# A change to a kernel

A Trainium2 kernel in Tile. Each change is traced through the code before it is run; then its result is given, and at the end why.

## The inputs

From the reference program:

~~~python
kernel_name = 'mk_flamingo_gated_d1_seqx_r2_ee6b0b'
~~~

The reference program's inputs, by name, type and shape:

~~~text
x: float32 [32, 100, 512]
ctx_1024: float32 [32, 722, 512]
mask_BxS2_bk1: bool [32, 722]
g_xattn: float32 [1]
g_ffn: float32 [1]
L0_xattn_W: float32 [512, 512]
L0_xattn_final_v: float32 [1, 512]
L0_ffn_clip_x: float32 [1]
L0_ffn_clip_down: float32 [1]
L0_ffn_w_gate: float32 [1408, 512]
L0_ffn_w_up: float32 [1408, 512]
L0_ffn_w_down: float32 [512, 1408]
~~~

## The kernel

This version passes the check below.

~~~python
import math
from contextlib import ExitStack
from functools import partial
import concourse.bass as bass
import concourse.tile as tile
from concourse import mybir
from concourse.masks import make_identity
from concourse._compat import with_exitstack
F32 = mybir.dt.float32
F32R = mybir.dt.float32r
BF16 = mybir.dt.bfloat16
I32 = mybir.dt.int32
U8 = mybir.dt.uint8
AF = mybir.ActivationFunctionType
ALU = mybir.AluOpType
AX = mybir.AxisListType
PSUM = bass.MemoryType.PSUM
P = 128
B, S, D = 32, 100, 512
S2 = 722
NL = 4
FF = 1408
NFC = D // P
NIC = FF // P
GB = 4
NG = B // GB
NP = B // 2
TB = GB * S
NT = B * S
NTT = NT // P
LN_EPS = 1e-5
QMAX = 127.0
MAGIC = 12582912.0
MASKED = -1e30
def _plan():
    order = [r for g in range(NG) for r in (g, B // 2 - 1 - g, B // 2 + g, B - 1 - g)]
    caps = []
    for r in order:
        u = (B - r) / (B + 1)
        c = S2 // 4 * (u + 0.75 * math.sqrt(u * (1.0 - u) / (B + 2))) + 1.0
        caps.append(min(S2 // 4, 2 * math.ceil(c / 2)))
    return order, caps
ORDER, CAPS = _plan()
NKG = [sum(CAPS[g * GB : (g + 1) * GB]) for g in range(NG)]
KMAX = max(CAPS)
NX = 16
def first_key(i):
    return sum(CAPS[i // GB * GB : i])
class Common:
    def __init__(self, nc, **kw):
        self.nc = nc
        self.__dict__.update(kw)
    def ln_stats(self, pool, src, mv, b):
        nc = self.nc
        st = pool.tile([S, nc.vector.BN_STATS_DIM], F32, tag="bnst", name=f"bnst{b}")
        nc.vector.bn_stats(st, src)
        nc.vector.bn_aggr(mv[:, b, :], st)
    def ln_rstd(self, mv, rstd, b0, n):
        nc, sl = self.nc, slice(b0, b0 + n)
        nc.gpsimd.tensor_scalar(rstd[:, sl], mv[:, sl, 1], LN_EPS, 1.0, ALU.add, ALU.mult)
        nc.gpsimd.tensor_tensor(rstd[:, sl], rstd[:, sl], self.nhalf[:, :n], ALU.pow)
    def ln_apply(self, dst, src, mv, rstd, b):
        self.nc.vector.tensor_scalar(dst, src, mv[:, b, 0:1], rstd[:, b : b + 1], ALU.subtract, ALU.mult)
    def weight_tile(self, pool, ps, src, row0, width, scale_col, dst):
        nc = self.nc
        pieces = [(c, min(D, width - c)) for c in range(0, width, D)]
        name = f"{dst.name}_{row0}"
        ws, wqs, inv = {}, {}, {}
        def load(k):
            c, n = pieces[k]
            ws[k] = pool.tile([P, n], F32, tag="wnat", bufs=4, name=f"wn_{name}_{c}")
            nc.sync.dma_start(out=ws[k], in_=src[row0 : row0 + P, c : c + n])
        def scale():
            big = pool.tile([P, len(pieces)], F32, tag="wbig", name=f"wb_{name}")
            for k in range(len(pieces)):
                nc.vector.tensor_reduce(big[:, k : k + 1], ws[k], AX.X, ALU.max, apply_absolute_value=True)
            if len(pieces) > 1:
                nc.vector.tensor_reduce(big[:, 0:1], big, AX.X, ALU.max)
            nc.vector.tensor_scalar_mul(scale_col, big[:, 0:1], 1.0 / QMAX)
            inv[0] = pool.tile([P, 1], F32, tag="winv", name=f"wi_{name}")
            nc.vector.reciprocal(inv[0], scale_col)
        def quantise(k):
            c, n = pieces[k]
            w = ws.pop(k)
            wqs[k] = pool.tile([P, n], BF16, tag="wq", bufs=4, name=f"wq_{name}_{c}")
            nc.gpsimd.tensor_scalar(w, w, inv[0], MAGIC, ALU.mult, ALU.add)
            nc.gpsimd.tensor_scalar(wqs[k], w, -MAGIC, 1.0, ALU.add, ALU.mult)
        def transpose(k):
            c0, m = pieces[k][0] // P, pieces[k][1] // P
            wq = wqs.pop(k)
            tp = ps.tile([P, m, P], BF16, tag="misc", name=f"wtp_{name}_{c0}")
            for c in range(m):
                nc.tensor.transpose(tp[:, c, :], wq[:, c * P : (c + 1) * P], self.identb)
            nc.scalar.copy(dst[:, c0 : c0 + m, row0 : row0 + P], tp)
        return load, scale, [(partial(quantise, k), partial(transpose, k)) for k in range(len(pieces))]
    def x2_prep(self, pool, ps, xn, i):
        nc = self.nc
        tp = ps.tile([P, NFC, S], F32, tag="misc", name=f"x2tp{i}")
        for c in range(NFC):
            nc.tensor.transpose(tp[:, c, :], xn[:, c * P : (c + 1) * P], self.ident[:S, :S])
        t = pool.tile([P, NFC * S], F32, tag="xs2", name=f"xs2_{i}")
        tp = tp.rearrange("p c s -> p (c s)")
        nc.scalar.copy(t, tp)
        nc.vector.tensor_reduce(self.amax[:, i : i + 1], tp, AX.X, ALU.max, apply_absolute_value=True)
        return lambda: nc.sync.dma_start(out=self.xn2_dram[bass.ds(self.batch(i), 1)].rearrange("o p n -> p (o n)"), in_=t)
    def weight_work(self):
        c = self
        work = [(c.w_gate, i * P, D, c.sg[:, i : i + 1], c.wgT) for i in range(NIC)]
        work += [(c.w_up, i * P, D, c.su[:, i : i + 1], c.wuT) for i in range(NIC)]
        work += [(c.w_down, i * P, FF, c.sd[:, i : i + 1], c.wdT) for i in range(NFC)]
        return work
def general_attention(tc, cm):
    nc = tc.nc
    KC = (S2 + P - 1) // P
    KLAST = S2 - (KC - 1) * P
    NFULL = (KC - 1) * P
    HALVES = ((0, 362), (362, 360))
    with ExitStack() as es:
        p2 = es.enter_context(tc.tile_pool(name="gp2", bufs=2))
        ps_k = es.enter_context(tc.tile_pool(name="gps_k", bufs=2, space=PSUM))
        ps_1 = es.enter_context(tc.tile_pool(name="gps_1", bufs=1, space=PSUM))
        wT = p2.tile([P, NFC, D], F32, name="wT", bufs=1)
        nc.sync.dma_start(out=wT, in_=cm.w_t.rearrange("(c p) h -> p c h", p=P))
        ctxT, vnat, msk, qT, kT, prob, pv, sums = ({} for _ in range(8))
        xr = cm.xr
        def load_x(g):
            for i in range(g * GB, (g + 1) * GB):
                cm.load_x(i)
        def load_ctx(b):
            v = cm.batch(b)
            c = p2.tile([P, S2 * NFC], F32, tag="ctxT", name=f"gctxT{b}")
            nc.sync.dma_start(out=c, in_=cm.ctx_t[bass.ds(v, 1)].rearrange("o p n -> p (o n)"))
            m = p2.tile([S, S2], U8, tag="mask", name=f"gmask{b}")
            nc.sync.dma_start(out=m, in_=cm.mask[bass.ds(v, 1), :].to_broadcast([S, S2]))
            t = p2.tile([P, KC, D], F32, tag="vnat", name=f"gvnat{b}")
            nc.sync.dma_start(out=t[:, : KC - 1, :],
                              in_=cm.ctx_nat[bass.ds(v, 1), :NFULL, :].rearrange("o (c p) d -> p (o c) d", p=P))
            nc.sync.dma_start(out=t[:KLAST, KC - 1, :],
                              in_=cm.ctx_nat[bass.ds(v, 1), NFULL:, :].rearrange("o p d -> p (o d)"))
            ctxT[b], msk[b], vnat[b] = c.rearrange("p (k c e) -> p k c e", c=NFC, e=2), m, t
        def ln1(g):
            for j in range(GB):
                cm.ln_stats(p2, xr[g * GB + j], cm.mv1, g * GB + j)
            cm.ln_rstd(cm.mv1, cm.rstd1, g * GB, GB)
        def ln2(g):
            cm.ln_rstd(cm.mv2, cm.rstd2, g * GB, GB)
            for j in range(GB):
                b = g * GB + j
                cm.ln_apply(xr[b], xr[b], cm.mv2, cm.rstd2, b)
                cm.x2_prep(p2, ps_1, xr[b], b)()
        def q_pair(pr):
            xnT = p2.tile([P, NFC, 2 * S], F32, tag="xnT", name=f"gxnT{pr}", bufs=1)
            for j in range(2):
                b = 2 * pr + j
                xn = p2.tile([S, D], F32, tag="xn", name=f"gxn{b}")
                cm.ln_apply(xn, xr[b], cm.mv1, cm.rstd1, b)
                tp = ps_1.tile([P, NFC, S], F32, tag="misc", name=f"gxtp{b}")
                for c in range(NFC):
                    nc.tensor.transpose(tp[:, c, :], xn[:, c * P : (c + 1) * P], cm.ident[:S, :S])
                nc.scalar.copy(xnT[:, :, j * S : (j + 1) * S], tp)
            q = p2.tile([P, NL, 2 * S], F32, tag="qT", name=f"gqT{pr}")
            for lp in range(NL // 2):
                qp = ps_1.tile([P, 2, 2 * S], F32, tag="misc", name=f"gqp{pr}_{lp}")
                for k in range(2):
                    l = 2 * lp + k
                    for c in range(NFC):
                        nc.tensor.matmul(qp[:, k, :], wT[:, c, l * P : (l + 1) * P], xnT[:, c, :],
                                         start=(c == 0), stop=(c == NFC - 1))
                for k in range(2):
                    l = 2 * lp + k
                    nc.vector.tensor_scalar(q[:, l, :], qp[:, k, :], 0.0, cm.fv[:, l : l + 1], ALU.max, ALU.mult)
            qT[pr] = q
        def k_proj(b, l):
            k = p2.tile([P, S2], F32, tag="kT", name=f"gkT{b}_{l}", bufs=3)
            for k0, n in HALVES:
                kp = ps_k.tile([P, n], F32, tag="kp", name=f"gkp{b}_{l}_{k0}")
                for c in range(NFC):
                    nc.tensor.matmul(kp, wT[:, c, l * P : (l + 1) * P],
                                     ctxT[b][:, k0 // 2 : (k0 + n) // 2, c, :],
                                     start=(c == 0), stop=(c == NFC - 1))
                if k0 == 0:
                    nc.scalar.activation(k[:, :n], kp, AF.Relu)
                else:
                    nc.vector.tensor_scalar_max(k[:, k0:], kp, 0.0)
            kT[b, l] = k
        def scores(b, l):
            k, pr = kT.pop((b, l)), b // 2
            sp = ps_1.tile([S, 2, 512], F32, tag="sc", name=f"gsc{b}_{l}")
            e = p2.tile([S, S2], F32, tag="prob", name=f"gprob{b}_{l}", bufs=3)
            for a, (k0, n) in enumerate(HALVES):
                nc.tensor.matmul(sp[:, a, :n], qT[pr][:, l, (b % 2) * S : (b % 2 + 1) * S], k[:, k0 : k0 + n],
                                 start=True, stop=True)
            for a, (k0, n) in enumerate(HALVES):
                nc.vector.scalar_tensor_tensor(e[:, k0 : k0 + n], msk[b][:, k0 : k0 + n], MASKED, sp[:, a, :n],
                                               ALU.mult, ALU.add)
            nmax = p2.tile([S, 1], F32, tag="nmax", name=f"gnmax{b}_{l}")
            nc.vector.tensor_reduce(nmax, e, AX.X, ALU.max, negate=True)
            if l == 0:
                sums[b] = p2.tile([S, NL], F32, tag="sums", name=f"gsums{b}")
            nc.scalar.activation(e, e, AF.Exp, bias=nmax, accum_out=sums[b][:, l : l + 1])
            prob[b, l] = e
        def prob_t(b, l):
            e = prob.pop((b, l))
            tp = ps_1.tile([P, 2, 512], F32, tag="pT", name=f"gpT{b}_{l}")
            eT = p2.tile([P, KC, S], F32, tag="eT", name=f"geT{b}_{l}")
            for c in range(KC - 1):
                nc.tensor.transpose(tp[:, 0, c * S : (c + 1) * S], e[:, c * P : (c + 1) * P], cm.ident[:S, :S])
            nc.tensor.transpose(tp[:KLAST, 1, :S], e[:, (KC - 1) * P :], cm.ident[:S, :S])
            nc.vector.tensor_copy(eT[:, : KC - 1, :].rearrange("p c s -> p (c s)"), tp[:, 0, : (KC - 1) * S])
            nc.scalar.copy(eT[:KLAST, KC - 1, :], tp[:KLAST, 1, :S])
            return eT
        def attend(b, l, eT):
            if l == 0:
                pv[b] = ps_1.tile([S, D], F32, tag="pv", name=f"gpv{b}")
            cols = slice(l * P, (l + 1) * P)
            for c in range(KC):
                kc = P if c < KC - 1 else KLAST
                nc.tensor.matmul(pv[b][:, cols], eT[:kc, c, :], vnat[b][:kc, c, cols],
                                 start=(c == 0), stop=(c == KC - 1))
            if l == NL - 1:
                r = p2.tile([S, NL], F32, tag="r", name=f"gr{b}")
                nc.vector.reciprocal(r, sums.pop(b))
                nc.vector.tensor_scalar_mul(r, r, cm.tanh_x[:S])
                for ll in range(NL):
                    cols = slice(ll * P, (ll + 1) * P)
                    nc.vector.scalar_tensor_tensor(xr[b][:, cols], pv[b][:, cols], r[:, ll : ll + 1], xr[b][:, cols],
                                                   ALU.mult, ALU.add)
                nc.sync.dma_start(out=cm.x2_dram[bass.ds(cm.batch(b), 1)].rearrange("o s d -> s (o d)"), in_=xr[b])
                cm.ln_stats(p2, xr[b], cm.mv2, b)
        weights = cm.weight_work()
        load_ctx(0)
        load_x(1)
        load_ctx(1)
        ln1(0)
        ln1(1)
        steps = [(b, l) for b in range(B) for l in range(NL)]
        n = len(steps)
        for i in range(n + 2):
            if i < n:
                b, l = steps[i]
                k_proj(b, l)
                if i == 0:
                    q_pair(0)
            eT = prob_t(*steps[i - 2]) if i >= 2 else None
            if 1 <= i <= n:
                scores(*steps[i - 1])
            if i >= 2:
                pb, pl = steps[i - 2]
                attend(pb, pl, eT)
                if pl == NL - 1:
                    if pb + 2 < B:
                        load_ctx(pb + 2)
                    if pb % GB == GB - 1:
                        g = pb // GB
                        ln2(g)
                        if g + 2 < NG:
                            load_x(g + 2)
                            ln1(g + 2)
            if i < n:
                if b % 2 == 1 and l == 1 and b // 2 + 1 < B // 2:
                    q_pair(b // 2 + 1)
                elif weights and b >= 2:
                    load, scale, parts = cm.weight_tile(p2, ps_1, *weights.pop(0))
                    for k in range(len(parts)):
                        load(k)
                    scale()
                    for part in parts:
                        for step in part:
                            step()
        assert not weights
def short_attention(tc, cm):
    nc = tc.nc
    with ExitStack() as es:
        p2 = es.enter_context(tc.tile_pool(name="w2", bufs=2))
        ps = es.enter_context(tc.tile_pool(name="wps", bufs=2, space=PSUM))
        nmask = p2.tile([B, KMAX], BF16, name="nmask", bufs=1)
        cH, cL, xn1, xT, qT, kT, val, prob, xn2, store, bias = ({} for _ in range(11))
        xr = cm.xr
        def load_ctx(g):
            for i in range(g * GB, (g + 1) * GB):
                cm.load_ctx(i)
        def load_v(i):
            v, val[i] = cm.batch(i), []
            for c in range(chunks(i)):
                t = p2.tile([P, D], F32, tag="v", name=f"v{i}_{c}", bufs=11)
                k0 = S2 - (chunks(i) - c) * P
                nc.sync.dma_start(out=t, in_=cm.ctx_nat[bass.ds(v, 1), k0 : k0 + P, :].rearrange("o p d -> p (o d)"))
                val[i].append(t)
        def chunks(i):
            return (CAPS[i] + P - 1) // P
        def split_ctx(g, each=False):
            cH[g] = p2.tile([P, NFC, NKG[g]], F32R, tag="cH", name=f"cH{g}", bufs=1)
            cL[g] = p2.tile([P, NFC, NKG[g]], F32R, tag="cL", name=f"cL{g}", bufs=1)
            pieces = [(first_key(i), CAPS[i]) for i in range(g * GB, (g + 1) * GB)] if each else [(0, NKG[g])]
            for k0, n in pieces:
                r = cm.raw[:, k0 * NFC : (k0 + n) * NFC].rearrange("p (k c e) -> p c k e", c=NFC, e=2)
                H, L = (t[g][:, :, k0 : k0 + n].rearrange("p c (k e) -> p c k e", e=2) for t in (cH, cL))
                nc.scalar.copy(H, r)
                nc.vector.tensor_tensor(L, r, H.bitcast(F32), ALU.subtract)
        def normalise(dst, src, mv, rstd, i):
            nb = p2.tile([S, 1], F32, tag="nb", name=f"nb_{dst.name}", bufs=3)
            nc.vector.scalar_tensor_tensor(nb, mv[:, i, 0:1], -1.0, rstd[:, i : i + 1], ALU.mult, ALU.mult)
            nc.scalar.activation(dst, src, AF.Identity, bias=nb, scale=rstd[:, i : i + 1])
        def ln1(i, n):
            for k in range(i, i + n):
                cm.ln_stats(p2, xr[k], cm.mv1, k)
            cm.ln_rstd(cm.mv1, cm.rstd1, i, n)
        def x_apply(i):
            xn1[i] = p2.tile([S, D], F32, tag="xn", name=f"xn{i}")
            normalise(xn1[i], xr[i], cm.mv1, cm.rstd1, i)
        def x_prep(i):
            g, j = i // GB, i % GB
            if j == 0:
                xT[g] = tuple(p2.tile([P, NFC, TB], F32R, tag=f"xT{n}", name=f"xT{n}{g}", bufs=1) for n in "HL")
            xn = xn1.pop(i)
            tp = ps.tile([P, NFC, S], F32, tag="misc", name=f"xtp{i}")
            for c in range(NFC):
                nc.tensor.transpose(tp[:, c, :], xn[:, c * P : (c + 1) * P], cm.ident[:S, :S])
            H, L = (t[:, :, j * S : (j + 1) * S] for t in xT[g])
            nc.scalar.copy(H, tp)
            nc.vector.tensor_tensor(L, tp, H.bitcast(F32), ALU.subtract)
        def project(dst, l, H, L):
            cols = slice(l * P, (l + 1) * P)
            terms = [(w, t, c) for w, t in ((cm.wH, H), (cm.wL, H), (cm.wH, L)) for c in range(NFC)]
            for n, (w, t, c) in enumerate(terms):
                nc.tensor.matmul(dst, w[:, c, cols], t[:, c, :], start=(n == 0), stop=(n == len(terms) - 1))
        def q_proj(g, l):
            if l == 0:
                qT[g] = p2.tile([P, NL, TB], F32, tag="qT", name=f"qT{g}")
            qp = ps.tile([P, TB], F32, tag="kp", name=f"qp{g}_{l}")
            project(qp, l, *xT[g])
            nc.vector.tensor_scalar(qT[g][:, l, :], qp, 0.0, cm.fv[:, l : l + 1], ALU.max, ALU.mult)
        def k_proj(g, l):
            if l == 0:
                kT[g] = p2.tile([P, NL, NKG[g]], F32, tag="kT", name=f"kT{g}")
            kp = ps.tile([P, NKG[g]], F32, tag="kp", name=f"kp{g}_{l}")
            project(kp, l, cH[g], cL[g])
            nc.scalar.activation(kT[g][:, l, :], kp, AF.Relu)
        units = [(i, h0, NL // chunks(i)) for i in range(B) for h0 in range(0, NL, NL // chunks(i))]
        of_group = [[n for n, u in enumerate(units) if u[0] // GB == g] for g in range(NG)]
        def scores(n):
            i, h0, nh = units[n]
            g, j, c = i // GB, i % GB, CAPS[i]
            w, k0 = chunks(i) * P, first_key(i)
            sp = ps.tile([S, nh, w], F32, tag="sc", name=f"sc{n}")
            nc.tensor.matmul(sp[:, :, :c], cm.pick[:, i : i + 1].to_broadcast([B, S]),
                             nmask[:, KMAX - c :].rearrange("b (o k) -> b o k", o=1).to_broadcast([B, nh, c]),
                             start=True, stop=False)
            for h in range(nh):
                nc.tensor.matmul(sp[:, h, :c], qT[g][:, h0 + h, j * S : (j + 1) * S], kT[g][:, h0 + h, k0 : k0 + c],
                                 start=False, stop=(h == nh - 1))
            e = p2.tile([S, nh, w], F32, tag="e", name=f"e{n}", bufs=3)
            if c < w:
                nc.gpsimd.memset(e[:, :, : w - c], 0.0)
            nmax = p2.tile([S, nh], F32, tag="nmax", name=f"nmax{n}")
            nc.vector.tensor_reduce(nmax, sp[:, :, :c], AX.X, ALU.max, negate=True)
            sums = p2.tile([S, nh], F32, tag="sums", name=f"sums{n}", bufs=3)
            for h in range(nh):
                nc.scalar.activation(e[:, h, w - c :], sp[:, h, :c], AF.Exp, bias=nmax[:, h : h + 1],
                                     accum_out=sums[:, h : h + 1])
            prob[n] = e, sums
        def prob_t(n):
            e, sums = prob[n]
            e = e.rearrange("s h k -> s (h k)")
            tp = ps.tile([P, 4, S], F32, tag="pT", name=f"pT{n}", bufs=1)
            for c in range(4):
                nc.tensor.transpose(tp[:, c, :], e[:, c * P : (c + 1) * P], cm.ident[:S, :S])
            eT = p2.tile([P, 4, S], F32, tag="eT", name=f"eT{n}")
            nc.scalar.copy(eT, tp)
            r = p2.tile([S, units[n][2], 1], F32, tag="r", name=f"r{n}")
            nc.vector.reciprocal(r[:, :, 0], sums)
            nc.vector.tensor_scalar_mul(r, r, cm.tanh_x[:S])
            prob[n] = eT, r
        def attend(n):
            i, h0, nh = units[n]
            eT, r = prob.pop(n)
            m = chunks(i)
            pv = ps.tile([S, nh, P], F32, tag="pv", name=f"pv{n}", bufs=1)
            for h in range(nh):
                cols = slice((h0 + h) * P, (h0 + h + 1) * P)
                for c in range(m):
                    nc.tensor.matmul(pv[:, h, :], eT[:, h * m + c, :], val[i][c][:, cols],
                                     start=(c == 0), stop=(c == m - 1))
            t = p2.tile([S, nh, P], F32, tag="av", name=f"av{n}")
            nc.vector.tensor_tensor(t, pv, r.to_broadcast([S, nh, P]), ALU.mult)
            xs = xr[i][:, h0 * P : (h0 + nh) * P]
            nc.gpsimd.tensor_tensor(xs, xs, t.rearrange("s h d -> s (h d)"), ALU.add)
        def ln2(i):
            cm.ln_stats(p2, xr[i], cm.mv2, i)
            cm.ln_rstd(cm.mv2, cm.rstd2, i, 1)
        def x2_apply(i):
            xn2[i] = p2.tile([S, D], F32, tag="xn2", name=f"xn2_{i}")
            normalise(xn2[i], xr[i], cm.mv2, cm.rstd2, i)
        def x2_prep(i):
            store[i] = cm.x2_prep(p2, ps, xn2.pop(i), i)
        def store_x2(i):
            nc.sync.dma_start(out=cm.x2_dram[bass.ds(cm.batch(i), 1)].rearrange("o s d -> s (o d)"), in_=xr[i])
        def store_xn2(i):
            store.pop(i)()
        ev = []
        def at(time, fn, *a):
            ev.append((time, len(ev), fn, a))
        nc.vector.tensor_scalar_mul(nmask, cm.mrow[:, S2 - KMAX :], MASKED)
        at(-2.0, split_ctx, 0, True)
        for g in range(NG):
            t0 = 8.0 * g
            for l in range(NL):
                at(t0 + (4.5 if g == 0 else 0.5) + l, q_proj, g, l)
                at(t0 + (0.5 if g == 0 else 4.5) + l, k_proj, g, l)
            for j in range(GB):
                i = g * GB + j
                at(t0 + 3.2 + 1.6 * j, load_v, i)
                if g > 0:
                    at(t0 - 11.8 + 2 * j, cm.load_x, i)
                if j % 2 == 0:
                    at(t0 - 6.0 + 1.5 * j, ln1, i, 2)
                at(t0 - 5.0 + j, x_apply, i)
                at(t0 - 3.9 + j, x_prep, i)
            if g > 0:
                at(t0 + 0.1, split_ctx, g)
                at(t0 - 6.0, load_ctx, g)
            nu = len(of_group[g])
            for k, n in enumerate(of_group[g]):
                t = t0 + 8.05 + 8.0 * k / nu
                at(t, scores, n)
                at(t + 1.4, prob_t, n)
                at(t + 2.4, attend, n)
                if k + 1 == nu or units[of_group[g][k + 1]][0] != units[n][0]:
                    i = units[n][0]
                    at(t + 3.3, ln2, i)
                    at(t + 4.0, x2_apply, i)
                    at(t + 4.9, x2_prep, i)
                    at(t + 4.4, store_x2, i)
                    at(t + 5.6, store_xn2, i)
        work = cm.weight_work()
        pieces = sum((w[2] + D - 1) // D for w in work)
        t = 1.0
        for w in work:
            load, scale, steps = cm.weight_tile(p2, ps, *w)
            dt = 57.0 / pieces
            for k in range(len(steps)):
                at(t + k * dt, load, k)
            last = t + (len(steps) - 1) * dt
            at(last + 1.2, scale)
            for k, (quantise, transpose) in enumerate(steps):
                at(last + 1.6 + k * dt, quantise)
                at(last + 3.4 + k * dt, transpose)
            t += len(steps) * dt
        for _, _, fn, a in sorted(ev, key=lambda e: e[:2]):
            fn(*a)
@with_exitstack
def gated_xattn_ffn(ctx: ExitStack, tc: tile.TileContext, x, ctx_nat, ctx_t, mask, plan, g_xattn, g_ffn,
                    w_t, final_v, clip_x, clip_down, w_gate, w_up, w_down, out):
    nc = tc.nc
    const = ctx.enter_context(tc.tile_pool(name="const", bufs=1))
    dram = ctx.enter_context(tc.tile_pool(name="dram", bufs=1, space=bass.MemoryType.DRAM))
    x2_dram = dram.tile([B, S, D], F32, name="x2d", tag="x2d")
    xn2_dram = dram.tile([B, P, NFC * S], F32, name="xn2d", tag="xn2d")
    es_w = ExitStack()
    wgu = es_w.enter_context(tc.tile_pool(name="wgu", bufs=1, side="right"))
    wgT = wgu.tile([P, NFC, FF], BF16, name="wgT")
    wuT = wgu.tile([P, NFC, FF], BF16, name="wuT")
    wdT = const.tile([P, NIC, D], BF16, name="wdT")
    sg = const.tile([P, NIC], F32, name="sg")
    su = const.tile([P, NIC], F32, name="su")
    sd = const.tile([P, NFC], F32, name="sd")
    es_a = ExitStack()
    apool = es_a.enter_context(tc.tile_pool(name="att", bufs=1, side="right"))
    mrow = apool.tile([B, S2], U8, name="mrow")
    nc.sync.dma_start(out=mrow, in_=mask)
    pl = const.tile([B, 2 * B + 2], F32, name="plan")
    nc.scalar.dma_start(out=pl, in_=plan)
    place, caps, index, tie = pl[:, :B], pl[0:1, B : 2 * B], pl[:, 2 * B : 2 * B + 1], pl[:, 2 * B + 1 :]
    es_s = ExitStack()
    start = es_s.enter_context(tc.tile_pool(name="start", bufs=1))
    wT = start.tile([P, NFC, D], F32, name="wT")
    for l in range(NL):
        nc.scalar.dma_start(out=wT[:, :, l * P : (l + 1) * P],
                            in_=w_t[:, l * P : (l + 1) * P].rearrange("(c p) h -> p c h", p=P))
    back = start.tile([B, S2], F32, name="back")
    nc.gpsimd.iota(back, [[-1, S2]], base=S2, channel_multiplier=0, allow_small_or_imprecise_dtypes=True)
    ident = const.tile([P, P], F32, name="ident")
    make_identity(nc, ident)
    ones = const.tile([P, P], F32, name="ones")
    nc.vector.memset(ones, 1.0)
    keys = apool.tile([B, 1], F32, name="keys")
    nc.vector.scalar_tensor_tensor(back, mrow, 0.0, back, ALU.is_equal, ALU.mult)
    nc.vector.tensor_reduce(keys, back, AX.X, ALU.max)
    skey = apool.tile([B, 1], F32, name="skey")
    nc.vector.tensor_scalar(skey, keys, float(B), tie, ALU.mult, ALU.add)
    diag = apool.tile([B, B], F32, name="diag")
    nc.vector.tensor_scalar_mul(diag, ident[:B, :B], skey)
    perm = const.tile([1, B], I32, name="perm")
    fits = apool.tile([1, B], F32, name="fits")
    flag = apool.tile([1, 1], I32, name="flag")
    pick = apool.tile([B, B], BF16, name="pick")
    with tc.tile_pool(name="ps_0", bufs=1, space=PSUM) as ps_0:
        krow = ps_0.tile([B, B], F32, name="krow")
        nc.tensor.matmul(krow, ones[:B, :B], diag, start=True, stop=True)
        nc.vector.tensor_scalar(diag, krow, skey, None, ALU.is_gt)
        rank = apool.tile([B, 1], F32, name="rank")
        nc.vector.tensor_reduce(rank, diag, AX.X, ALU.add)
        nc.vector.tensor_scalar(diag, place, rank, None, ALU.is_equal)
        row = ps_0.tile([1, 2, B], F32, name="row")
        nc.tensor.matmul(row[:, 0, :], index, diag, start=True, stop=True)
        nc.tensor.matmul(row[:, 1, :], keys, diag, start=True, stop=True)
        nc.vector.tensor_copy(perm, row[:, 0, :])
        nc.vector.tensor_tensor(fits, row[:, 1, :], caps, ALU.is_le)
        nc.vector.scalar_tensor_tensor(fits, row[:, 1, :], 1.0, fits, ALU.is_ge, ALU.mult)
        nc.vector.tensor_reduce(flag, fits, AX.X, ALU.min)
    nc.vector.tensor_copy(pick, diag)
    regs = {}
    def batch(i):
        if i not in regs:
            regs[i] = nc.values_load(perm[0:1, i : i + 1], engines=[mybir.EngineType.SP], min_val=0, max_val=B - 1,
                                     skip_runtime_bounds_check_because="a batch's index, by its rank")
        return regs[i]
    raw_ctx = apool.tile([P, max(NKG) * NFC], F32, name="raw_ctx")
    xtiles = [apool.tile([S, D], F32, name=f"x{n}") for n in range(NX)]
    xr = {i: xtiles[i % NX] for i in range(B)}
    def load_ctx(i):
        k0, n = first_key(i) * NFC, CAPS[i] * NFC
        nc.sync.dma_start(out=raw_ctx[:, k0 : k0 + n],
                          in_=ctx_t[bass.ds(batch(i), 1), :, S2 * NFC - n :].rearrange("o p n -> p (o n)"))
    def load_x(i):
        nc.sync.dma_start(out=xr[i], in_=x[bass.ds(batch(i), 1)].rearrange("o p d -> p (o d)"))
    for i in range(GB):
        load_ctx(i)
    for i in range(GB):
        load_x(i)
    wH = apool.tile([P, NFC, D], F32R, name="wH")
    wL = apool.tile([P, NFC, D], F32R, name="wL")
    for l in range(NL):
        cols = slice(l * P, (l + 1) * P)
        nc.scalar.copy(wH[:, :, cols], wT[:, :, cols])
        nc.vector.tensor_tensor(wL[:, :, cols], wT[:, :, cols], wH[:, :, cols].bitcast(F32), ALU.subtract)
    es_s.close()
    identb = const.tile([P, P], BF16, name="identb")
    nc.vector.tensor_copy(identb, ident)
    nmagic = const.tile([P, 1], F32, name="nmagic")
    nc.gpsimd.memset(nmagic, -MAGIC)
    pmagic = const.tile([P, 1], F32, name="pmagic")
    nc.gpsimd.memset(pmagic, MAGIC)
    nhalf = const.tile([S, GB], F32, name="nhalf")
    nc.gpsimd.memset(nhalf, -0.5)
    amax = const.tile([P, B], F32, name="amax")
    raw = const.tile([P, 4], F32, name="raw")
    for j, src in enumerate((g_xattn, g_ffn, clip_x, clip_down)):
        nc.gpsimd.dma_start(out=raw[:, j : j + 1], in_=src.rearrange("(o n) -> o n", o=1).to_broadcast([P, 1]))
    act = const.tile([P, 4], F32, name="act")
    nc.scalar.activation(act[:, 2:4], raw[:, 2:4], AF.Sigmoid)
    nc.scalar.activation(act[:, 0:2], raw[:, 0:2], AF.Tanh)
    tanh_x, tanh_f, sig_x, sig_d = (act[:, j : j + 1] for j in range(4))
    fv = const.tile([P, NL], F32, name="fv")
    nc.gpsimd.dma_start(out=fv, in_=final_v)
    mv1 = apool.tile([S, B, 2], F32, name="mv1")
    rstd1 = apool.tile([S, B], F32, name="rstd1")
    mv2 = apool.tile([S, B, 2], F32, name="mv2")
    rstd2 = apool.tile([S, B], F32, name="rstd2")
    cm = Common(nc, ident=ident, identb=identb, nhalf=nhalf, amax=amax, tanh_x=tanh_x, fv=fv, xr=xr, w_t=w_t, wH=wH, wL=wL,
                mv1=mv1, rstd1=rstd1, mv2=mv2, rstd2=rstd2, x2_dram=x2_dram, xn2_dram=xn2_dram,
                w_gate=w_gate, w_up=w_up, w_down=w_down, wgT=wgT, wuT=wuT, wdT=wdT, sg=sg, su=su, sd=sd,
                batch=batch, load_x=load_x, load_ctx=load_ctx, raw=raw_ctx, ctx_nat=ctx_nat, ctx_t=ctx_t, mask=mask, mrow=mrow, pick=pick)
    ok = nc.values_load(flag[0:1, 0:1], min_val=0, max_val=1,
                        skip_runtime_bounds_check_because="the least of zeros and ones")
    first = dict(regs)
    with tc.If(ok == 1, preferred_fallthrough_block=True) as cond:
        short_attention(tc, cm)
    with cond.Else():
        regs.clear()
        regs.update(first)
        general_attention(tc, cm)
    es_a.close()
    small = ctx.enter_context(tc.tile_pool(name="small", bufs=1))
    def global_scale(pool, ps, parts, sig, name):
        mx = pool.tile([P, 1], F32, name=f"mx_{name}")
        nc.vector.tensor_reduce(mx, parts, AX.X, ALU.max)
        row = ps.tile([1, P], F32, name=f"row_{name}", tag="gs", bufs=1)
        nc.tensor.transpose(row, mx, ident)
        gm = pool.tile([1, 1], F32, name=f"gm_{name}")
        nc.vector.tensor_reduce(gm, row, AX.X, ALU.max)
        col = ps.tile([P, 1], F32, name=f"col_{name}", tag="gs", bufs=1)
        nc.tensor.matmul(col, ones[0:1, :], gm, start=True, stop=True)
        sc = pool.tile([P, 1], F32, name=f"sc_{name}")
        nc.vector.tensor_scalar(sc, col, sig, 1.0 / QMAX, ALU.mult, ALU.mult)
        inv = pool.tile([P, 1], F32, name=f"inv_{name}")
        nc.vector.reciprocal(inv, sc)
        return sc, inv
    hpool = ctx.enter_context(tc.tile_pool(name="h", bufs=1))
    h = hpool.tile([P, NIC, NT], F32, name="h")
    hmax = small.tile([P, NG * NIC], F32, name="hmax")
    with tc.tile_pool(name="ffn", bufs=2) as fp, tc.tile_pool(name="ps_f", bufs=3, space=PSUM) as ps_f:
        xs, xq = {}, {}
        def load(g):
            xs[g] = fp.tile([P, GB, NFC, S], F32, name=f"xs{g}", tag="xs")
            nc.sync.dma_start(out=xs[g], in_=xn2_dram[g * GB : (g + 1) * GB].rearrange("j p (c s) -> p j c s", c=NFC))
        def quantise_x(g, parts):
            xq[g] = fp.tile([P, GB, NFC, S], BF16, name=f"xq{g}", tag="xq")
            n = NFC // parts
            for c in range(0, NFC, n):
                t, q = xs[g][:, :, c : c + n, :], xq[g][:, :, c : c + n, :]
                nc.scalar.activation(t, t, AF.Identity, bias=pmagic, scale=sx_inv)
                nc.vector.tensor_scalar(t, t, MAGIC + QMAX, MAGIC - QMAX - 1.0, ALU.min, ALU.max)
                if parts > 1:
                    nc.vector.tensor_scalar(q, t, MAGIC, None, ALU.subtract)
                else:
                    nc.gpsimd.tensor_scalar(q, t, -MAGIC, 1.0, ALU.add, ALU.mult)
        load(0)
        load(1)
        sx, sx_inv = global_scale(small, ps_f, amax, sig_x, "x")
        sgx = small.tile([P, NIC], F32, name="sgx")
        sux = small.tile([P, NIC], F32, name="sux")
        quantise_x(0, NFC)
        nc.vector.tensor_scalar_mul(sgx, sg, sx)
        nc.vector.tensor_scalar_mul(sux, su, sx)
        for g in range(NG):
            for i in range(NIC):
                gp = ps_f.tile([P, TB], F32, name=f"gp{g}_{i}", tag="gp")
                up = ps_f.tile([P, TB], F32, name=f"up{g}_{i}", tag="up")
                for dst, w in ((gp, wgT), (up, wuT)):
                    for c in range(NFC):
                        nc.tensor.matmul(dst, w[:, c, i * P : (i + 1) * P], xq[g][:, :, c, :],
                                         start=(c == 0), stop=(c == NFC - 1))
                hs = h[:, i, g * TB : (g + 1) * TB]
                sl = fp.tile([P, TB], F32, name=f"sl{g}_{i}", tag="sl")
                nc.scalar.activation(sl, gp, AF.Silu, scale=sgx[:, i : i + 1])
                nc.vector.scalar_tensor_tensor(hs, up, sux[:, i : i + 1], sl, ALU.mult, ALU.mult)
                nc.vector.tensor_reduce(hmax[:, g * NIC + i : g * NIC + i + 1], hs, AX.X, ALU.max,
                                        apply_absolute_value=True)
                if i == 2 and g + 1 < NG:
                    quantise_x(g + 1, 1)
                if i == 4 and g + 2 < NG:
                    load(g + 2)
    es_w.close()
    with tc.tile_pool(name="o", bufs=4) as op, tc.tile_pool(name="ps_o", bufs=4, space=PSUM) as ps_o:
        sdp = ps_o.tile([P, D], F32, name="sdp", tag="sdp", bufs=1)
        for c in range(NFC):
            dg = op.tile([P, P], F32, name=f"dg{c}", tag="dg")
            nc.gpsimd.tensor_scalar(dg, ident, sd[:, c : c + 1], 1.0, ALU.mult, ALU.mult)
            nc.tensor.matmul(sdp[:, c * P : (c + 1) * P], ones, dg, start=True, stop=True)
        sh, sh_inv = global_scale(small, ps_o, hmax, sig_d, "h")
        shf = small.tile([P, 1], F32, name="shf")
        oscale = small.tile([P, D], F32, name="oscale")
        x2 = {}
        def load2(t):
            x2[t] = op.tile([P, D], F32, name=f"x2_{t}", tag="x2")
            nc.sync.dma_start(out=x2[t], in_=x2_dram.rearrange("b s d -> (b s) d")[t * P : (t + 1) * P, :])
        for t in range(3):
            load2(t)
        for t in range(NTT):
            hs = h[:, :, t * P : (t + 1) * P]
            hq = op.tile([P, NIC, P], BF16, name=f"hq{t}", tag="hq", bufs=3)
            nc.vector.tensor_scalar(hs, hs, sh_inv, MAGIC, ALU.mult, ALU.add)
            nc.vector.tensor_scalar(hs, hs, MAGIC + QMAX, MAGIC - QMAX - 1.0, ALU.min, ALU.max)
            nc.scalar.activation(hq, hs, AF.Identity, bias=nmagic)
            if t == 0:
                nc.vector.tensor_scalar_mul(shf, sh, tanh_f)
                nc.vector.tensor_scalar_mul(oscale, sdp, shf)
            if t + 3 < NTT:
                load2(t + 3)
            o = ps_o.tile([P, D], F32, name=f"o{t}", tag="o", bufs=3)
            for i in range(NIC):
                nc.tensor.matmul(o, hq[:, i, :], wdT[:, i, :], start=(i == 0), stop=(i == NIC - 1))
            os = op.tile([P, D], F32, name=f"os{t}", tag="os")
            nc.vector.tensor_tensor(os, o, oscale, ALU.mult)
            nc.gpsimd.tensor_tensor(os, os, x2.pop(t), ALU.add)
            nc.sync.dma_start(out=out[t * P : (t + 1) * P, :], in_=os)
def kernel(**inputs):
    import numpy as np
    import concourse.bacc as bacc
    from concourse.bass_utils import run_bass_kernel_spmd
    a = {k: np.asarray(v) for k, v in inputs.items()}
    arrays = {
        "x": a["x"],
        "ctx_nat": a["ctx_1024"],
        "ctx_t": a["ctx_1024"].reshape(B, S2 // 2, 2, NFC, P).transpose(0, 4, 1, 3, 2).reshape(B, P, S2 * NFC),
        "mask": a["mask_BxS2_bk1"],
        "plan": np.stack([np.array(ORDER + CAPS + [b, B - 1 - b], np.float32) for b in range(B)]),
        "g_xattn": a["g_xattn"],
        "g_ffn": a["g_ffn"],
        "w_t": a["L0_xattn_W"].T,
        "final_v": a["L0_xattn_final_v"].reshape(NL, P).T,
        "clip_x": a["L0_ffn_clip_x"],
        "clip_down": a["L0_ffn_clip_down"],
        "w_gate": a["L0_ffn_w_gate"],
        "w_up": a["L0_ffn_w_up"],
        "w_down": a["L0_ffn_w_down"],
    }
    nc = bacc.Bacc("TRN2", target_bir_lowering=False, num_devices=1)
    feeds, args = {}, []
    for name, v in arrays.items():
        v = np.ascontiguousarray(v)
        feeds[f"in_{name}_dram"] = v
        args.append(nc.dram_tensor(f"in_{name}_dram", v.shape, mybir.dt.from_np(v.dtype), kind="ExternalInput").ap())
    args.append(nc.dram_tensor("out_0_dram", (NT, D), F32, kind="ExternalOutput").ap())
    with tile.TileContext(nc) as tc:
        gated_xattn_ffn(tc, *args)
    r = run_bass_kernel_spmd(nc, [feeds], core_ids=[0])
    return r.results[0]["out_0_dram"].reshape(B, S, D)
~~~

## The check

Each version is built for the chip and then run in the instruction-level simulator with its race detector on. The run must end, and the outputs must be finite and agree with the reference within bounds. A version can fail by a data race, a semaphore race, a deadlock, NaN or inf, wrong values, a read of memory that it has not written, or a refusal by the build. The simulator fills memory that was never written with NaN and refuses most reads of bytes that still belong to an earlier tile. Tile gives a tile its slot at its first write; tiles of one tag take their slots in the order in which the code first writes them, while other ready work may be reordered; a deadlock over slots is found when the kernel is built.

## Change 1, to the kernel above

~~~diff
--- before.py
+++ after.py
@@ -414,8 +414,8 @@
                     at(t0 - 11.8 + 2 * j, cm.load_x, i)
                 if j % 2 == 0:
                     at(t0 - 6.0 + 1.5 * j, ln1, i, 2)
-                at(t0 - 5.0 + j, x_apply, i)
-                at(t0 - 3.9 + j, x_prep, i)
+                at(t0 - (1.2 if g == 1 else 5.0) + (0.3 if g == 1 else 1) * j, x_apply, i)
+                at(t0 - (0.45 if g == 1 else 3.9) + (0.25 if g == 1 else 1) * j, x_prep, i)
             if g > 0:
                 at(t0 + 0.1, split_ctx, g)
                 at(t0 - 6.0, load_ctx, g)
@@ -446,8 +446,9 @@
                 at(last + 1.6 + k * dt, quantise)
                 at(last + 3.4 + k * dt, transpose)
             t += len(steps) * dt
-        for _, _, fn, a in sorted(ev, key=lambda e: e[:2]):
-            fn(*a)
+        with tc.manual_schedule(engines={mybir.EngineType.PE}):
+            for _, _, fn, a in sorted(ev, key=lambda e: e[:2]):
+                fn(*a)
 @with_exitstack
 def gated_xattn_ffn(ctx: ExitStack, tc: tile.TileContext, x, ctx_nat, ctx_t, mask, plan, g_xattn, g_ffn,
                     w_t, final_v, clip_x, clip_down, w_gate, w_up, w_down, out):
~~~

### Trace

1. The hunks.
 - Hunk 1 moves `x_apply` and `x_prep` for g == 1 only. It touches tags `xn` (2 slots), `nb` (3), `misc` (2 PSUM slots) and `xTH`/`xTL` (1 slot each).
 - Hunk 2 wraps event replay in `tc.manual_schedule(engines={mybir.EngineType.PE})`, so TensorE keeps written order. It touches every tag whose slot a TensorE instruction fills or frees. No shape, operand or bank size changes.

2. Times, by hand. For g=1, t0=8: applies of 4,5,6,7 fall at 6.8, 7.1, 7.4, 7.7; preps at 7.55, 7.8, 8.05, 8.3. For g=0 the terms reduce to -5+j and -3.9+j; for g=7 (t0=56) to 51+j and 52.1+j, as before.

3. Are the g=1 inputs ready? `load_x` of 4..7 is at -3.8, -1.8, 0.2, 2.2; `ln1` of (4,5) is at 2.0 and of (6,7) at 3.5. All precede 6.8. The consumer `q_proj(1, 0)` is at 8.5, after the last prep at 8.3. Every column of `xT[1]` is written before it is read.

4. `xT` has `bufs=1`. Does a fixed TensorE order trap its eviction? `xT[1]` is first written by `nc.scalar.copy(H, tp)` in prep 4 and needs the last reader of `xT[0]`, `q_proj(0, 3)` at 4.5+3=7.5. That precedes 7.55. At the old time 4.1, preps 4 and 5 would have held both `misc` slots while a third misc write stood before 7.5 in TensorE order; the move removes this. For g≥2, `q_proj(g-1, 3)` is at t0-4.5 and the first prep at t0-3.9, also safe.

5. `xn` has two slots, and apply 6 (7.4) now stands before prep 4 (7.55). Is that a cycle? The apply is a ScalarE activation waiting for prep 4's transposes. Those need `xn4` (written at 6.8), a `misc` slot and earlier TensorE work. TensorE work between 7.4 and 7.55 is `q_proj(0, 3)` and perhaps a weight transpose, neither reading `xn6`. ScalarE is not in the manual set, so ready copies may go ahead of apply 6. Prep 4's eviction copy does not read `xn6` either. Apply 7 waits for prep 5 at 7.8, which reads `xn5`. No cycle. `nb7` reuses `nb4`, whose reader is apply 4; closed.

6. `misc` also carries weight and x2 transposes. Weight evictions write resident `wgT`/`wuT`/`wdT` and need no slot. x2 evictions write `xs2` (2), freed by a store DMA that needs no later TensorE work. Hence each misc tile drains without later TensorE work.

7. `cH`/`cL`, one slot: `split_ctx(g)` is at t0+0.1; the last `k_proj(g-1)` is at t0-0.5, or 3.5 for g=1. `k_proj(g, 0)` follows at t0+4.5. `qT`/`kT`, two slots: group g-2's scores end before t0, since its last unit starts by t0-16+8.05+6.67=t0-1.28. `kp` drains into these.

8. Attention tags. Caps exceed 128 for ranks up to 10 (rank 10 gives 132, rank 11 gives 128), so groups 0..4 have 5 units and groups 5..7 have 6; spacing 1.6 or 1.333. `e` has 3 slots: reuse needs `prob_t(n-3)`, at latest t-4+1.4=t-2.6. `eT` has 2: it needs `attend(n-2)`, at latest t-2.667+2.4=t-0.267, before `prob_t(n)` at t+1.4. `pT` and `pv` have one slot each: the `pT` drain needs that `eT` slot, and the `pv` drain feeds `av`, freed by GpSimd. `sc` drains into `e`. All close in written order.

9. `v`, 11 slots, 5 or 6 tiles a group: a tile 11 back belongs to group g-2 or older, or to the start of g-1 only if more than 11 tiles had passed, which 6+6=12 in groups 5 and 6 and in groups 6 and 7 does not harm. Its attends end by about t0+0.85+0.27; group g's first attend is t0+10.45. `xn2`, 2 slots: prep is 0.9 after apply, within spacing.

10. Weights: 34 pieces, dt=57/34=1.676. `wq`, 4 slots, lives about 1.8 between quantise and transpose, so about two are live. For a down row, the fifth `wnat` load at 6.70 follows the first quantise at 4.95; the sixth at 8.38 follows 6.63. No later transpose is needed.

11. Hazards: `start=True` of the pick matmul and its following head matmuls keep their order within one bank. Dependencies on `xr`, `mv1` and `rstd1` stay tracked, and the moved calls cross no new writer of `xr[4..7]`; their first attention update is after 16. The internals of `manual_schedule` are not printed.

12. Weighing: no fault was found. The riskiest new access is apply 6 into the slot of `xn4` before prep 4 is written; it closes because prep 4 needs `xn4`, a `misc` slot and `q_proj(0, 3)` at 7.5, and none of these waits for apply 6. A slot deadlock is the remaining risk; a pass is forecast.

Verdict before the run: it passes the check (chance of passing: 84 in 100).

### Result

The version passed the check.

## Why change 1 passed

A near version deadlocked:

~~~text
DeadlockException: Deadlock detected!
Tile xTH1_399 (needed by I-406, InstTensorCopy from kernel.py::320) is waiting for a slot of tag 'xTH' of pool 'w2' (bufs=1); all of that tag's slots are held by xTH0_229.
Tile xtp5_452 (needed by I-453, InstMatmult from kernel.py::318) is waiting for a slot of tag 'misc' of pool 'wps' (bufs=2); all of that tag's slots are held by wtp_wgT_65_0_0_417, xtp4_401.
If the tiles on a line above must be live at the same time, raise bufs= for their tag or give some of them another tag.
  line 697, in kernel: with tile.TileContext(nc) as tc:
~~~

From that version to this one:

~~~diff
--- before.py
+++ after.py
@@ -415,6 +415,6 @@
                 if j % 2 == 0:
                     at(t0 - 6.0 + 1.5 * j, ln1, i, 2)
-                at(t0 - 5.0 + j, x_apply, i)
-                at(t0 - 3.9 + j, x_prep, i)
+                at(t0 - (1.2 if g == 1 else 5.0) + (0.3 if g == 1 else 1) * j, x_apply, i)
+                at(t0 - (0.45 if g == 1 else 3.9) + (0.25 if g == 1 else 1) * j, x_prep, i)
             if g > 0:
                 at(t0 + 0.1, split_ctx, g)
@@ -447,5 +447,5 @@
                 at(last + 3.4 + k * dt, transpose)
             t += len(steps) * dt
-        with tc.manual_schedule():
+        with tc.manual_schedule(engines={mybir.EngineType.PE}):
             for _, _, fn, a in sorted(ev, key=lambda e: e[:2]):
                 fn(*a)
~~~

The tight place is the single slot of `xT` (`bufs=1`). Prep 4's `nc.scalar.copy(H, tp)` first writes `xTH1`, so it waits until `q_proj(0, 3)`, at 4.5+3=7.5, has read `xTH0`. Until that copy runs, `xtp4` keeps one of the two `misc` slots.

The passing version puts the g=1 preps at 7.55, 7.8, 8.05 and 8.3. With TensorE in written order, the freeing reads come before prep 4's transposes.

In the near version prep 4 stood at 4.1, the first weight transpose at 4.4 and prep 5 at 5.1. The message shows `xTH1_399` waiting on `xTH0_229`, and `xtp5_452` waiting on `misc` slots held by `wtp_wgT_65_0_0_417` and `xtp4_401`. Likely, bare `manual_schedule()` also fixed ScalarE's order, so the weight eviction stood behind the blocked `xTH1` copy. Prep 5's transposes then blocked TensorE ahead of the remaining group 0 query projections.

Freeing ScalarE alone would probably not suffice (not run). Preps 4 and 5 would hold both slots, and the next weight transpose, at 4.4+1.676=6.08, still precedes 7.5. The retiming removes this cycle.

The rule comes from the message and the code: a tile's slot must not depend on work that a fixed order places behind its own writer.

On a chip. No chip run of this version is shown, and a pass in the simulator leaves that open.

The trace in hindsight. The forecast was right. Step 4 decided it, naming the `xT` slot, the two `misc` slots and the 7.5 read; it described the TensorE-only case, while the near message shows a weight tile in place of prep 5's.

Step 3 is false in "`ln1` of (4,5) is at 2.0 and of (6,7) at 3.5": with j=2 the second is 8-6+3=5.0, still before 6.8.

Step 9 is false for the g-1 tile in "Its attends end by about t0+0.85+0.27": group 7's last `v` tile reuses group 6's first, whose attends end at t0-8+8.05+1.333+2.4=t0+3.78, before that load at t0+8.0.

Steps 5 and 11 rested on `manual_schedule`, whose internals are not printed. The result settles the slot-deadlock doubt for the build.

To carry over. When a change fixes an engine's written order, check each single-slot tile's last reader against the next tile's first writer, and count which shared PSUM slots stay held while that writer waits. Which engines are fixed decides whether unrelated evictions can pass the blocked copy.
